# A change to a kernel

A Trainium2 kernel in raw Bass. Each change is traced through the code before it is run; then its result is given, and at the end why.

## The kernel

This version passes the check below. Parts that the changes do not touch are left out, as marked.

~~~python
from contextlib import ExitStack
import concourse.bass as bass
from concourse import mybir
F32 = mybir.dt.float32
F32R = mybir.dt.float32r
I32 = mybir.dt.int32
U32 = mybir.dt.uint32
ALU = mybir.AluOpType
ACT = mybir.ActivationFunctionType
AX = mybir.AxisListType
P = 128
class Chain:
    def __init__(self, eng, sem):
        self.eng, self.sem, self.n = eng, sem, 0
    def done(self, ins):
        self.n += 1
        ins.then_inc(self.sem, 1)
    def wait(self):
        self.eng.wait_ge(self.sem, self.n)
QUADS = 4
def attention_plan():
    plan = []
    for b in range(2):
        plan += [("k", b, i) for i in range(3)] + [("q", b, i) for i in range(2)]
        if b:
            plan += [("av", 3, part) for part in range(8)]
        q0 = b * QUADS
        plan += [("v", b, 0), ("max", q0, 0), ("v", b, 1), ("max", q0, 1), ("v", b, 2), ("max", q0, 2),
                 ("max", q0, 3), ("row", q0)]
        for q in range(q0, q0 + QUADS):
            for kt in range(9):
                plan.append(("st", q, kt))
                if q > q0 and kt >= 1:
                    plan.append(("av", q - 1, kt - 1))
                if q + 1 < q0 + QUADS:
                    if kt in (0, 2, 3, 5):
                        plan.append(("max", q + 1, (0, 2, 3, 5).index(kt)))
                    if kt == 7:
                        plan.append(("row", q + 1))
                done = q - 2 if q % 2 else q - 1
                if q in (3, 4, 7):
                    if kt == 2:
                        plan.append(("turn", done))
                    if kt in (4, 6):
                        plan.append(("out", done, kt // 2 - 2))
    plan += [("av", 7, part) for part in range(8)] + [("turn", 7), ("out", 7, 0), ("out", 7, 1)]
    return plan
def av_part(part):
    return [divmod(n, 9) for n in range(part * 9 // 2, (part + 1) * 9 // 2)]
def xattn_moe(nc, x, ctx_in, ln_m_g, ln_m_b, ln_l_g, ln_l_b, Wq, Wkv, Wout, group_c, expert_c, e_bias,
              wg, wu, wd, sg, su, sd, out):
    B, S, D = x.shape
    CT = ctx_in.shape[1]
    INNER = Wq.shape[1]
    DH = 64
    H = INNER // DH
    HP = H // 2
    DT = D // P
    QT_N = S // P
    NT = B * QT_N
    NTOK = B * S
    KEYS = S + CT
    KT_N = QT_N + 1
    G, E = group_c.shape[0], expert_c.shape[0]
    TOPG, TOPK = G // 2, 4
    PER_G = E // G
    HID = wg.shape[2]
    HT = HID // P
    CAP = max(1, int(NTOK / E * TOPK * 1.25))
    CTL = -(-CAP // P)
    CROWS = -(-CAP // CTL)
    CAP_TILES = [(c, min(CROWS, CAP - c)) for c in range(0, CAP, CROWS)]
    SLOTS = E * CAP
    ROWS = NTOK + CAP
    EPS = 1e-5
    GE = G + E
    JOBS_A = B * DT * 2 + DT + DT
    PLAN = attention_plan()
    RING = [ev for ev in PLAN if ev[0] in ("k", "q", "v", "row", "turn", "out")]
    JOB = {ev: n for n, ev in enumerate(RING)}
    JOBS_HP = len(RING)
    J_HT = JOBS_A + HP * JOBS_HP
    J_SHARED = J_HT + NT // 4 * DT
    J_EXPERT = J_SHARED + NT
    assert JOBS_A % 2 == JOBS_HP % 2 == J_SHARED % 2 == J_EXPERT % 2 == 0
    NCHUNK = NTOK // 512
    HI_HP = 10
    WPIECES = 4
    tbl = nc.dram_tensor("slot_table", [SLOTS + NTOK * TOPK, 2], I32, kind="Internal").ap()
    hrows = nc.dram_tensor("h_rows", [ROWS, D], F32, kind="Internal").ap()
    acc = nc.dram_tensor("acc_rows", [ROWS, D], F32, kind="Internal").ap()
    with ExitStack() as stack:
        def sb(name, shape, dt=F32):
            return stack.enter_context(nc.sbuf_tensor(name, shape, dt))
        def sem(name):
            return stack.enter_context(nc.semaphore(name))
# ... lines 97 to 102 left out
        W = DT * HID
        R_KV, R_REST = 2 * DT * B * KEYS, 6 * W + 2 * HT * 512
        arena_r = sb("arena_r", [P, R_KV + R_REST], F32R)
        arena = sb("arena", [P, 6 * W + 4 * CTL * D + 4 * D + 4 * 512])
        def carver(mem, start=0):
            at = [start]
            def carve(words, pattern=None, **dims):
                at[0] += words
                part = mem[:, at[0] - words:at[0]]
                return part.rearrange(pattern, **dims) if pattern else part
            return carve
        carve = carver(arena_r)
        kvT_hi, kvT_lo = (carve(DT * B * KEYS, "p (k n) -> p k n", k=DT) for _ in range(2))
        k1, k2 = ([carve(KEYS + 1) for _ in range(2)] for _ in range(2))
        q1, q2 = ([carve(S) for _ in range(2)] for _ in range(2))
        w_hi, w_lo = (carve(DT * 2 * P, "p (k c n) -> p k c n", k=DT, c=2) for _ in range(2))
        neg = [carve(P) for _ in range(2)]
        carve = carver(arena)
        probsT = carve(2 * KT_N * 512, "p (a k n) -> p a k n", a=2, k=KT_N)
        vals = carve(KT_N * 2 * (DH + 1), "p (k h n) -> p k h n", k=KT_N, h=2)
        w_hp = carve(DT * 3 * P, "p (k c n) -> p k c n", k=DT, c=3)
        o_sb, oT = (carve(4 * P, "p (t n) -> p t n", t=4) for _ in range(2))
        carve = carver(arena_r)
        ws_hi, ws_lo = [None, carve(3 * W)], [None, carve(3 * W)]
        xe_hi, xe_lo = (carve(DT * CAP, "p (k n) -> p k n", k=DT) for _ in range(2))
        carve = carver(arena_r, R_KV)
        ws_hi[0], ws_lo[0] = carve(3 * W), carve(3 * W)
        hid_hi, hid_lo = (carve(HT * 512, "p (k n) -> p k n", k=HT) for _ in range(2))
        carve = carver(arena)
# ... lines 132 to 136 left out
        def gate_up(w, i):
            return w[:, i * W:(i + 1) * W].rearrange("p (k n) -> p k n", k=DT)
        def down_of(w):
            return w[:, 2 * W:3 * W].rearrange("p (k n) -> p k n", k=HT)
        carve = carver(arena, 6 * W)
# ... lines 142 to 147 left out
        ident = sb("ident", [P, P])
# ... lines 149 to 155 left out
        cen = sb("cen", [GE, D])
        cstat = sb("cstat", [GE, 4])
        cT = sb("cT", [P, DT, GE])
# ... lines 159 to 163 left out
        rinv = sb("rinv", [P, 4])
# ... lines 165 to 174 left out
        before = sb("before", [P, NT, E])
# ... lines 176 to 182 left out
        ROWK = [slice(0, DH), slice(DH, P)]
        OTHER = [slice(DH, P), slice(0, DH)]
        MROW = [slice(DH, DH + 4), slice(0, 4)]
# ... lines 186 to 188 left out
        ps_m = stack.enter_context(nc.psum_tensor("ps_m", [P, 3, 512], F32))
        ps_st = stack.enter_context(nc.psum_tensor("ps_st", [P, 2, 512], F32))
        ps_o = stack.enter_context(nc.psum_tensor("ps_o", [P, 512], F32))
        ps_t = [stack.enter_context(nc.psum_tensor(f"ps_t{i}", [P, 512], F32)) for i in range(2)]
# ... lines 193 to 197 left out
        w_in = sem("w_in")
# ... lines 199 to 207 left out
        z_ready = sem("z_ready")
        job_ready = [sem(f"job_ready{i}") for i in range(2)]
        job_free = [sem(f"job_free{i}") for i in range(2)]
# ... lines 211 to 213 left out
        pair_hi = sem("pair_hi")
        w_split = sem("w_split")
        w_hi_ready = sem("w_hi_ready")
# ... lines 217 to 219 left out
        st_ready = sem("st_ready")
        exp_done = sem("exp_done")
        o_ready = sem("o_ready")
        o_free = sem("o_free")
        rinv_ready = sem("rinv_ready")
# ... lines 225 to 256 left out
        def bank_free(eng, j, more=0):
            eng.wait_ge(job_free[j % 2], j // 2 + 1 + more)
        def job_done(eng, j, more=0):
            eng.wait_ge(job_free[j % 2], j // 2 + 2 + more)
        def job_filled(eng, j, more=0):
            eng.wait_ge(job_ready[j % 2], j // 2 + 1 + more)
        block = stack.enter_context(nc.Block())
        @block.sync
        def _(sp):
# ... lines 266 to 279 left out
            sp.dma_start(tbl[0:SLOTS, :].rearrange("(e c) w -> e (c w)", e=E),
                         tinit[:, :, :].rearrange("e c w -> e (c w)")).then_inc(init_out, 16)
            def load_pair(hp):
                for i, (w, col) in enumerate(((Wq, 0), (Wkv, 0), (Wkv, INNER))):
                    sp.dma_start(w_hp[:, :, i, :],
                                 w[:, bass.ds(hp * P + col, P)].rearrange("(k p) n -> p k n", p=P))\
                      .then_inc(w_in, 16)
            load_pair(0)
            with sp.Fori(0, HP - 1) as hp:
                job_filled(sp, JOBS_A + JOB["v", B - 1, 2], hp * (JOBS_HP // 2))
                load_pair(hp + 1)
            def load_weights(slot, gate, up, down):
                for i, w in enumerate((gate, up, down)):
                    sp.dma_start(w_raw[slot][:, i * W:(i + 1) * W].rearrange("p (k n) -> p k n", n=w.shape[-1]),
                                 w).then_inc(ew_in[slot], 16)
            def of_expert(w, e):
                return w[bass.ds(e, 1)].rearrange("o (k p) n -> p (o k) n", p=P)
# ... lines 297 to 311 left out
            def load_ids(dst, e, done):
                sp.dma_start(dst[0:CROWS, 0:CTL - 1, :],
                             tbl[bass.ds(e * CAP, (CTL - 1) * CROWS), :].rearrange("(c p) w -> p c w", p=CROWS))\
                  .then_inc(done, 16)
                lo, rows = CAP_TILES[-1]
                sp.dma_start(dst[0:rows, CTL - 1, :], tbl[bass.ds(e * CAP + lo, rows), :]).then_inc(done, 16)
            def feed(par, turn, weights):
                e = turn * 2 + par
                sp.wait_ge(job_ready[1], (J_EXPERT // 2 - 2 + 1) + e)
                load_ids(ids_g[:, par], e, idg_in[par])
                if weights:
                    sp.wait_ge(w_lo_done, e * WPIECES)
                    load_weights((par + 1) % 2, *(of_expert(w, e) for w in (wg, wu, wd)))
                sp.wait_ge(ysb_free, e + 1)
                load_ids(ids_s[:, par], e, ids_in[par])
# ... lines 327 to 385 left out
            def gather(par, turn):
                pool.wait_ge(hrows_out, 16 * (NT // 4))
                pool.wait_ge(idg_in[par], turn * 32 + 32)
                pool.sem_inc(pool_step, 1)
                for c, (_, rows) in enumerate(CAP_TILES):
                    pool.indirect_dma_start(
                        out=xg[par][0:rows, c, :], out_offset=None, in_=hrows[:, :],
                        in_offset=bass.IndirectOffsetOnAxis(ap=ids_g[0:rows, par, c, 0:1].bitcast(U32), axis=0))\
                        .then_inc(rows_in[par], 16)
# ... lines 395 to 417 left out
        def _(pe):
            pe.wait_ge(consts, 2)
            j = 0
            for b in range(B):
                pe.wait_ge(z_ready, b + 1)
                for k in range(DT):
                    for half in range(2):
                        bank_free(pe, j)
                        for i in range(4):
                            mm = pe.transpose(ps_t[j % 2][:, i * P:(i + 1) * P],
                                              z_sb[:, b * QT_N + half * 4 + i, k * P:(k + 1) * P], ident[:, :])
                        mm.then_inc(job_ready[j % 2], 1)
                        j += 1
            pe.wait_ge(z_ready, B + 1)
            for k in range(DT):
                bank_free(pe, j)
                for b in range(B):
                    mm = pe.transpose(ps_t[j % 2][:, b * P:b * P + CT], zc_sb[:, b, k * P:(k + 1) * P],
                                      ident[0:CT, 0:CT])
                mm.then_inc(job_ready[j % 2], 1)
                j += 1
            pe.wait_ge(z_ready, B + 2)
            for k in range(DT):
                bank_free(pe, j)
                pe.transpose(ps_t[j % 2][:, 0:GE], cen[:, k * P:(k + 1) * P], ident[0:GE, 0:GE])\
                  .then_inc(job_ready[j % 2], 1)
                j += 1
# ... lines 445 to 447 left out
            def product(ps, pairs):
                for n, (a, m) in enumerate(pairs):
                    mm = pe.matmul(ps, a, m, start=(n == 0), stop=(n == len(pairs) - 1))
                return mm
            def split_pairs(a_hi, a_lo, m_hi, m_lo):
                return [(a_hi, m_hi), (a_hi, m_lo), (a_lo, m_hi)]
# ... lines 454 to 457 left out
            with pe.Fori(0, HP) as hp:
                more = hp * (JOBS_HP // 2)
                pe.wait_ge(w_in, hp * 48 + 48)
                pe.wait_ge(w_split, hp + 1)
                for ev in PLAN:
                    kind, a = ev[0], ev[1]
                    if ev in JOB:
                        jn = JOBS_A + JOB[ev]
                        bank = ps_t[jn % 2]
                        bank_free(pe, jn, more)
                    if kind in "kq":
                        lo, w = ((0, 512), (512, 512), (S, CT))[ev[2]]
# ... lines 470 to 473 left out
                        else:
                            pairs = [p for k in range(DT)
                                     for p in split_pairs(w_hi[:, k, c, :], w_lo[:, k, c, :],
                                                          kvT_hi[:, k, lo:lo + w], kvT_lo[:, k, lo:lo + w])]
                        product(bank[:, 0:w], pairs).then_inc(job_ready[jn % 2], 1)
                    if kind == "v":
                        for s_, t in enumerate(((0, 1, 2, 3), (4, 5, 6, 7), (8,))[ev[2]]):
                            rows = P if t < QT_N else CT
                            lo = a * KEYS + t * P
                            mm = product(bank[0:rows, s_ * P:(s_ + 1) * P],
                                         [(kvT[:, k, lo:lo + rows], w_hp[:, k, 2, :]) for k in range(DT)])
                        mm.then_inc(job_ready[jn % 2], 1)
                    if kind == "max":
                        b, h, half = a // QUADS, a % 2, a % QUADS // 2
                        if a % QUADS == 0 and ev[2] == 0:
                            for i in range(2):
                                job_done(pe, JOBS_A + JOB["q", b, i], more)
                        pe.wait_ge(max_done, hp * (8 * 4) + a * 4 + ev[2] + 1)
                        c = half * 512 + ev[2] * P
                        for lo, w in ((0, 512), (512, 512), (S, CT + 1)):
                            mm = pe.matmul(scores_m[:, lo:lo + w], q1[h][ROWK[h], c:c + P],
                                           k1[h][ROWK[h], lo:lo + w], start=True, stop=True)
                        mm.then_inc(max_ready, 1)
                    if kind == "row":
                        pe.wait_ge(max_done, hp * (8 * 4) + a * 4 + 4 + 1)
                        pe.matmul(bank[:, :], neg[a % 2], ident4[:, :, :].rearrange("p a n -> p (a n)"),
                                  start=True, stop=True).then_inc(job_ready[jn % 2], 1)
                    if kind == "st":
                        b, h, c, kt = a // QUADS, a % 2, a % QUADS // 2 * 512, ev[2]
                        if kt == 0:
                            job_done(pe, JOBS_A + JOB["row", a], more)
                        if kt == 0 and a % QUADS == 0:
                            pe.wait_ge(copies_in[b], hp * 64 + 64)
                        n = a * 9 + kt
                        pe.wait_ge(exp_done, hp * 72 + n + 1)
                        rows = P if kt < QT_N else CT
                        r = slice(kt * P, kt * P + rows)
# ... lines 511 to 514 left out
                    if kind == "av":
                        if ev[2] == 0:
                            pe.wait_ge(o_free, hp * 8 + a + 1)
                            pe.wait_ge(exp_done, hp * 72 + a * 9 + 9 + 2)
                            job_done(pe, JOBS_A + JOB["v", a // QUADS, 2], more)
                        for qt, kt in av_part(ev[2]):
                            rows = P if kt < QT_N else CT
                            mm = pe.matmul(ps_o[:, qt * (DH + 1):(qt + 1) * (DH + 1)],
                                           probsT[0:rows, a % 2, kt, qt * P:(qt + 1) * P],
                                           vals[0:rows, kt, a % 2, :], start=(kt == 0), stop=(kt == KT_N - 1))
                        if ev[2] == 7:
                            mm.then_inc(o_ready, 1)
                    if kind == "turn":
                        pe.wait_ge(o_free, hp * 8 + a + 2)
                        for t in range(4):
                            mm = pe.transpose(bank[:, t * P:(t + 1) * P], o_sb[:, t, :], ident[:, :])
                        mm.then_inc(job_ready[jn % 2], 1)
                    if kind == "out":
                        if ev[2] == 0:
                            job_done(pe, JOBS_A + JOB["turn", a], more)
                        for i in range(2):
                            mm = pe.matmul(bank[:, i * D:(i + 1) * D], oT[:, ev[2] * 2 + i, :],
                                           wout_sb[:, bass.ds(hp, 1), :].rearrange("p o n -> p (o n)"),
                                           start=True, stop=True)
                        mm.then_inc(job_ready[jn % 2], 1)
            j = J_HT
            def turn_h(g):
                nonlocal j
                pe.wait_ge(h_ready, g + 1)
                for k in range(DT):
                    bank_free(pe, j)
                    for i in range(4):
                        mm = pe.transpose(ps_t[j % 2][:, i * P:(i + 1) * P],
                                          h_sb[:, g * 4 + i, k * P:(k + 1) * P], ident[:, :])
                    mm.then_inc(job_ready[j % 2], 1)
                    j += 1
            for g in range(NT // 4):
# ... lines 552 to 566 left out
            def up(slot, width, x_hi, x_lo, g0):
                for ht in range(HT):
                    pe.wait_ge(gu_free, g0 + ht + 1)
                    c = slice(ht * P, (ht + 1) * P)
                    for i, bank in enumerate((ps_m, ps_st)):
                        w_h, w_l = gate_up(ws_hi[slot], i), gate_up(ws_lo[slot], i)
                        mm = product(bank[:, ht % 2, 0:width],
                                     [p for k in range(DT)
                                      for p in split_pairs(w_h[:, k, c], w_l[:, k, c], x_hi(k), x_lo(k))])
                    mm.then_inc(gu_ready, 1)
            def down_pairs(slot, lo, rows):
                d_h, d_l = down_of(ws_hi[slot]), down_of(ws_lo[slot])
                return [p for k in range(HT)
                        for p in split_pairs(hid_hi[:, k, lo:lo + rows], hid_lo[:, k, lo:lo + rows],
                                             d_h[:, k, :], d_l[:, k, :])]
# ... lines 582 to 591 left out
            def turn_rows(par, turn):
                pe.wait_ge(rows_in[par], turn * (16 * CTL) + 16 * CTL)
                for k in range(DT):
                    jj = J_EXPERT + par * DT + k
                    bank_free(pe, jj, turn * DT)
                    for c, (lo, rows) in enumerate(CAP_TILES):
                        mm = pe.transpose(ps_t[jj % 2][:, lo:lo + rows], xg[par][0:rows, c, k * P:(k + 1) * P],
                                          ident[0:rows, 0:rows])
                    mm.then_inc(job_ready[jj % 2], 1)
            def expert_up(par, turn):
                e = turn * 2 + par
                pe.wait_ge(w_lo_done, e * WPIECES + 2 * WPIECES)
                for k in range(DT):
                    job_done(pe, J_EXPERT + par * DT + k, turn * DT)
                up((par + 1) % 2, CAP, lambda k: xe_hi[:, k, :], lambda k: xe_lo[:, k, :],
                   NCHUNK * HT + turn * (2 * HT) + par * HT)
            def expert_down(par, turn):
                y0 = turn * (2 * CTL) + par * CTL
                pe.wait_ge(hid_done, NCHUNK * HT + turn * (2 * HT) + par * HT + HT + 2)
                for c, (lo, rows) in enumerate(CAP_TILES):
                    pe.wait_ge(ysb_ready, y0 + c + 1)
                    product(ey_bank[(par * CTL + c) % 2][0:rows, 0:D], down_pairs((par + 1) % 2, lo, rows))\
                        .then_inc(ey_ready, 1)
# ... lines 615 to 629 left out
        def _(dve):
# ... lines 631 to 639 left out
            def spread(src, sts, lo, n, rows=P):
                for t in range(n):
                    seq.done(dve.bn_stats(sts[0:rows, t, :], src[0:rows, t, :]))
                seq.wait()
                for t in range(n):
                    ins = dve.bn_aggr(mv[0:rows, lo + t, :], sts[0:rows, t, :])
                    seq.done(ins)
                seq.wait()
            def normed(dst, src, lo, n, rows=P):
                seq.done(dve.reciprocal(rstd[0:rows, lo:lo + n], std[0:rows, lo:lo + n]))
                seq.wait()
                for t in range(n):
                    seq.done(dve.tensor_scalar(dst[0:rows, t, :], src[0:rows, t, :], mv[0:rows, lo + t, 0:1],
                                               rstd[0:rows, lo + t:lo + t + 1], ALU.subtract, ALU.mult))
                seq.wait()
# ... lines 655 to 705 left out
            for k in range(DT):
                jj = B * DT * 2 + DT + k
                job_filled(dve, jj)
                dve.tensor_copy(cT[:, k, :], ps_t[jj % 2][:, 0:GE]).then_inc(job_free[jj % 2], 1)
            dve.wait_ge(pair_consts, 1)
            seq.done(dve.tensor_copy(ident4[:, :, :], ident[:, :].unsqueeze(1).broadcast_to([P, 4, P])))
            seq.done(dve.memset(vals[:, :, :, DH:DH + 1], 1.0))
            seq.wait()
            dve.sem_inc(ones_ready, 1)
            dve.wait_ge(w_in, 48)
            with dve.Fori(0, HP) as hp:
                more = hp * (JOBS_HP // 2)
                dve.wait_ge(w_hi_ready, hp + 1)
                dve.tensor_tensor(w_lo[:, :, :, :], w_hp[:, :, 0:2, :], w_hi[:, :, :, :].bitcast(F32), ALU.subtract)\
                   .then_inc(w_split, 1)
                for ev in PLAN:
                    kind, a = ev[0], ev[1]
                    if ev in JOB:
                        jn = JOBS_A + JOB[ev]
                        bank, free = ps_t[jn % 2], job_free[jn % 2]
                    if kind in "kq":
                        lo, w = ((0, 512), (512, 512), (S, CT))[ev[2]]
                        dve.wait_ge(pair_hi, hp * HI_HP + a * 5 + (ev[2] if kind == "k" else 3 + ev[2]) + 1)
                        for h in range(2):
# ... lines 730 to 732 left out
                            else:
                                ins = dve.scalar_tensor_tensor(q2[h][ROWK[h], lo:lo + w], bank[ROWK[h], 0:w],
                                                               DH ** -0.5, q1[h][ROWK[h], lo:lo + w].bitcast(F32),
                                                               ALU.mult, ALU.subtract)
                        ins.then_inc(free, 1)
                    if kind == "v":
                        t, n = ((0, 4), (4, 4), (8, 1))[ev[2]]
                        rows = P if t < QT_N else CT
                        job_filled(dve, jn, more)
                        dve.tensor_copy(vals[0:rows, t:t + n, :, 0:DH],
                                        bank[0:rows, 0:n * P].rearrange("p (t h d) -> p t h d", t=n, h=2))\
                           .then_inc(free, 1)
                    if kind == "max":
                        dve.wait_ge(max_ready, hp * 32 + a * 4 + ev[2] + 1)
                        c = MROW[a % 2].start + ev[2]
                        dve.tensor_reduce(neg[a % 2][:, c:c + 1], scores_m[:, 0:KEYS], AX.X, ALU.max, negate=True)\
                           .then_inc(max_done, 1)
                    if kind == "row":
# ... lines 751 to 753 left out
                        dve.tensor_tensor(q2[a % 2][r, c:c + 512], bank[r, :],
                                          mask4[r, :, :].rearrange("p a n -> p (a n)"), ALU.mult).then_inc(free, 1)
                    if kind == "av" and ev[2] == 7:
                        o = ps_o[:, 0:4 * (DH + 1)].rearrange("p (t n) -> p t n", t=4)
                        dve.wait_ge(o_ready, hp * 8 + a + 1)
                        dve.reciprocal(rinv[:, :], o[:, :, DH]).then_inc(rinv_ready, 1)
                        dve.wait_ge(rinv_ready, hp * 8 + a + 1)
                        dve.tensor_tensor(o_sb[:, :, (a % 2) * DH:(a % 2 + 1) * DH], o[:, :, 0:DH],
                                          rinv[:, :].unsqueeze(2).broadcast_to([P, 4, DH]), ALU.mult)\
                           .then_inc(o_free, 1)
                    if kind == "out":
                        t = a // QUADS * QT_N + a % QUADS // 2 * 4 + ev[2] * 2
                        job_filled(dve, jn, more)
                        dve.tensor_tensor(x_sb[:, t:t + 2, :], x_sb[:, t:t + 2, :],
                                          bank[:, :].rearrange("p (t n) -> p t n", t=2), ALU.add).then_inc(free, 1)
            def weights_lo(slot, idx, piece):
                c = slice(piece * 3 * W // WPIECES, (piece + 1) * 3 * W // WPIECES)
                dve.wait_ge(w_hi_done, idx + 1)
                dve.tensor_tensor(ws_lo[slot][:, c], w_raw[slot][:, c], ws_hi[slot][:, c].bitcast(F32),
                                  ALU.subtract).then_inc(w_lo_done, 1)
            job_done(dve, J_HT - 2)
            job_done(dve, J_HT - 1)
# ... lines 776 to 807 left out
            def top4(src, width):
                for t in range(NT):
                    seq.done(dve.max(top8[:, t, :], src[:, t, 0:width]))
                seq.wait()
                for t in range(NT):
                    seq.done(dve.max_index(top8i[:, t, :], top8[:, t, :], src[:, t, 0:width]))
                seq.wait()
                seq.done(dve.tensor_copy(topf[:, :, :], top8i[:, :, 0:TOPK]))
                seq.wait()
            def hot(dst, width):
                seq.done(dve.tensor_tensor(dst, topf[:, :, :].unsqueeze(3).broadcast_to([P, NT, TOPK, width]),
                                           iota_e[:, 0:width].unsqueeze(1).unsqueeze(1)
                                           .broadcast_to([P, NT, TOPK, width]), ALU.is_equal))
                seq.wait()
# ... lines 822 to 879 left out
                def low(ht):
                    dve.wait_ge(hid_hi_done, g0 + ht + 1)
                    dve.tensor_tensor(hid_lo[:, ht, 0:width], hid32[ht % 2][:, 0:width],
                                      hid_hi[:, ht, 0:width].bitcast(F32), ALU.subtract).then_inc(hid_done, 1)
# ... lines 884 to 904 left out
            def rows_lo(par, turn):
                for k in range(DT):
                    jn = J_EXPERT + par * DT + k
                    dve.wait_ge(xe_hi_done, turn * (2 * DT) + par * DT + k + 1)
                    dve.tensor_tensor(xe_lo[:, k, :], ps_t[jn % 2][:, 0:CAP], xe_hi[:, k, :].bitcast(F32),
                                      ALU.subtract).then_inc(job_free[jn % 2], 1)
            def expert(par, turn, more=True):
                n = turn * (2 * WPIECES) + (par + 2) * WPIECES
                hidden(NCHUNK * HT + turn * (2 * HT) + par * HT, CAP,
                       (lambda ht: weights_lo(par, n + ht, ht)) if more else None)
                if more:
                    rows_lo((par + 1) % 2, turn + par)
# ... lines 917 to 925 left out
        def _(act):
            act.sem_inc(ysb_ready, 2)
            act.wait_ge(consts, 2)
            def root(n, lo, cnt, rows=P):
                act.wait_ge(var_ready, n)
                act.activation(std[0:rows, lo:lo + cnt], mv[0:rows, lo:lo + cnt, 1], ACT.Sqrt, bias=eps[0:rows, :])\
                   .then_inc(std_ready, 1)
# ... lines 933 to 942 left out
            for k in range(DT):
                for b in range(B):
                    c = slice(b * KEYS, (b + 1) * KEYS)
                    act.activation(kvT_hi[:, k, c], kvT[:, k, c], ACT.Copy).then_inc(kv_hi, 1)
            act.preload_act_table(ACT.Exp)
            act.sem_inc(exp_done, 2)
            with act.Fori(0, HP) as hp:
                more = hp * (JOBS_HP // 2)
                act.wait_ge(w_in, hp * 48 + 48)
                act.activation(w_hi[:, :, :, :], w_hp[:, :, 0:2, :], ACT.Copy).then_inc(w_hi_ready, 1)
                for ev in PLAN:
                    kind, a = ev[0], ev[1]
                    if ev in JOB:
                        jn = JOBS_A + JOB[ev]
                        bank = ps_t[jn % 2]
                    if kind in "kq":
                        lo, w = ((0, 512), (512, 512), (S, CT))[ev[2]]
                        job_filled(act, jn, more)
                        for h in range(2):
                            ins = act.activation((k1 if kind == "k" else q1)[h][ROWK[h], lo:lo + w], bank[ROWK[h], 0:w],
                                                 ACT.Copy, scale=1.0 if kind == "k" else DH ** -0.5)
                        ins.then_inc(pair_hi, 1)
                    if kind == "st":
                        n = a * 9 + ev[2]
                        rows = P if ev[2] < QT_N else CT
                        act.wait_ge(st_ready, hp * 72 + n + 1)
                        act.activation(probsT[0:rows, a % 2, ev[2], :], ps_st[0:rows, n % 2, :], ACT.Exp)\
                           .then_inc(exp_done, 1)
                    if kind == "turn":
                        job_filled(act, jn, more)
                        act.activation(oT[:, :, :].rearrange("p t n -> p (t n)"), bank[:, :], ACT.Copy)\
                           .then_inc(job_free[jn % 2], 1)
# ... lines 975 to 977 left out
            for g in range(NT // 4):
                act.wait_ge(h_ready, g + 1)
                for t in range(g * 4, g * 4 + 4):
                    ins = act.activation(sq_junk[:, :], h_sb[:, t, :], ACT.Square, accum_out=ssq[:, t:t + 1])
                    ins.then_inc(act_seq, 1)
                    act.wait_ge(act_seq, 1 + t + 1)
                for k in range(DT):
# ... lines 985 to 988 left out
            def weights_hi(slot, piece):
                c = slice(piece * 3 * W // WPIECES, (piece + 1) * 3 * W // WPIECES)
                act.activation(ws_hi[slot][:, c], w_raw[slot][:, c], ACT.Copy).then_inc(w_hi_done, 1)
# ... lines 992 to 999 left out
                def high(ht):
                    act.wait_ge(gu_free, g0 + ht + 2 + 1)
                    act.activation(hid_hi[:, ht, 0:width], hid32[ht % 2][:, 0:width], ACT.Copy)\
                       .then_inc(hid_hi_done, 1)
# ... lines 1004 to 1014 left out
            def rows_hi(par, turn):
                for k in range(DT):
                    jn = J_EXPERT + par * DT + k
                    job_filled(act, jn, turn * DT)
                    act.activation(xe_hi[:, k, :], ps_t[jn % 2][:, 0:CAP], ACT.Copy).then_inc(xe_hi_done, 1)
# ... lines 1020 to 1043 left out
_INS = ['x', 'ctx_1024', 'L0_xattn_ln_m_g', 'L0_xattn_ln_m_b', 'L0_xattn_ln_l_g', 'L0_xattn_ln_l_b', 'L0_xattn_Wq',
        'L0_xattn_Wkv', 'L0_xattn_Wout', 'L0_ffn_group_centroids', 'L0_ffn_expert_centroids', 'L0_ffn_bias',
        'L0_ffn_wg', 'L0_ffn_wu', 'L0_ffn_wd', 'L0_ffn_sg', 'L0_ffn_su', 'L0_ffn_sd']
def kernel(**inputs):
# ... lines 1048 to 1053 left out
    for name in _INS:
        a = _np.ascontiguousarray(inputs[name])
        arrays[f"in_{name}_dram"] = a
        args.append(nc.dram_tensor(f"in_{name}_dram", a.shape, _mybir.dt.from_np(a.dtype), kind="ExternalInput").ap())
    out = nc.dram_tensor("out_0_dram", inputs['x'].shape, F32, kind="ExternalOutput").ap()
# ... lines 1059 to 1062 left out
~~~

## The check

Each version is built for the chip and then run in the instruction-level simulator with its race detector on. The run must end, and the outputs must be finite and agree with the reference within bounds. A version can fail by a data race, a semaphore race, a deadlock, NaN or inf, wrong values, a read of memory that it has not written, or a refusal by the build. The simulator fills memory that was never written with NaN and refuses most reads of bytes that still belong to an earlier tile.

## Change 1, to the kernel above

~~~diff
--- before.py
+++ after.py
@@ -18,35 +18,46 @@
     def wait(self):
         self.eng.wait_ge(self.sem, self.n)
 QUADS = 4
+KEY_TILES = 9
+PROJECT = [("k", 0), ("k", 1), ("q", 0), ("q", 1), ("k", 2)]
 def attention_plan():
-    plan = []
+    def projections(b, before=None):
+        events = []
+        for n, (kind, i) in enumerate(PROJECT):
+            events.append((kind, b, i))
+            if before is not None:
+                events += [("av", before, part) for part in ((0, 1), (2, 3), (4, 5), (6,), (7, 8))[n]]
+        q0 = b * QUADS
+        events += [("v", b, 0), ("max", q0, 0), ("v", b, 1), ("max", q0, 1), ("v", b, 2), ("max", q0, 2)]
+        if before is not None:
+            events += [("out", before, 0), ("out", before, 1)]
+        return events + [("max", q0, 3)]
+    loop = []
     for b in range(2):
-        plan += [("k", b, i) for i in range(3)] + [("q", b, i) for i in range(2)]
+        q0 = b * QUADS
         if b:
-            plan += [("av", 3, part) for part in range(8)]
-        q0 = b * QUADS
-        plan += [("v", b, 0), ("max", q0, 0), ("v", b, 1), ("max", q0, 1), ("v", b, 2), ("max", q0, 2),
-                 ("max", q0, 3), ("row", q0)]
+            loop += [(ev, 0) for ev in projections(b, q0 - 1)]
+        loop.append((("row", q0), 0))
         for q in range(q0, q0 + QUADS):
-            for kt in range(9):
-                plan.append(("st", q, kt))
-                if q > q0 and kt >= 1:
-                    plan.append(("av", q - 1, kt - 1))
+            for kt in range(KEY_TILES):
+                loop.append((("st", q, kt), 0))
+                if q > q0:
+                    loop.append((("av", q - 1, kt), 0))
                 if q + 1 < q0 + QUADS:
-                    if kt in (0, 2, 3, 5):
-                        plan.append(("max", q + 1, (0, 2, 3, 5).index(kt)))
+                    if kt in (0, 1, 3, 5):
+                        loop.append((("max", q + 1, (0, 1, 3, 5).index(kt)), 0))
                     if kt == 7:
-                        plan.append(("row", q + 1))
-                done = q - 2 if q % 2 else q - 1
-                if q in (3, 4, 7):
-                    if kt == 2:
-                        plan.append(("turn", done))
-                    if kt in (4, 6):
-                        plan.append(("out", done, kt // 2 - 2))
-    plan += [("av", 7, part) for part in range(8)] + [("turn", 7), ("out", 7, 0), ("out", 7, 1)]
-    return plan
-def av_part(part):
-    return [divmod(n, 9) for n in range(part * 9 // 2, (part + 1) * 9 // 2)]
+                        loop.append((("row", q + 1), 0))
+                if q == q0 + 3 and kt in (2, 4):
+                    loop.append((("out", q - 2, kt // 2 - 1), 0))
+                if q == 7 and kt == 6:
+                    loop.append((("w", 0), 1))
+    last = 2 * QUADS - 1
+    loop += [(ev, 0 if ev[1] == last else 1) for ev in projections(0, last)]
+    before = [("w", 0)] + projections(0)
+    ring = [ev for ev in before if ev[0] in ("k", "q", "v")] + [("out", last, 0), ("out", last, 1)]
+    ring += [ev for ev, ahead in loop if ev[0] in ("k", "q", "v", "row", "out") and ev not in ring]
+    return [(ev, 0) for ev in before], loop, ring
 def xattn_moe(nc, x, ctx_in, ln_m_g, ln_m_b, ln_l_g, ln_l_b, Wq, Wkv, Wout, group_c, expert_c, e_bias,
               wg, wu, wd, sg, su, sd, out):
     B, S, D = x.shape
@@ -74,12 +85,13 @@
     ROWS = NTOK + CAP
     EPS = 1e-5
     GE = G + E
-    JOBS_A = B * DT * 2 + DT + DT
-    PLAN = attention_plan()
-    RING = [ev for ev in PLAN if ev[0] in ("k", "q", "v", "row", "turn", "out")]
-    JOB = {ev: n for n, ev in enumerate(RING)}
+    JOBS_A = B * DT * 2 + DT
+    BEFORE, LOOP, RING = attention_plan()
+    LAST = [item for item in LOOP if item[1] == 0]
     JOBS_HP = len(RING)
-    J_HT = JOBS_A + HP * JOBS_HP
+    J_CEN = JOBS_A + 8
+    J_HT = JOBS_A + HP * JOBS_HP + 2
+    assert DT == 2 and KT_N == KEY_TILES
     J_SHARED = J_HT + NT // 4 * DT
     J_EXPERT = J_SHARED + NT
     assert JOBS_A % 2 == JOBS_HP % 2 == J_SHARED % 2 == J_EXPERT % 2 == 0
@@ -103,7 +115,7 @@
         W = DT * HID
         R_KV, R_REST = 2 * DT * B * KEYS, 6 * W + 2 * HT * 512
         arena_r = sb("arena_r", [P, R_KV + R_REST], F32R)
-        arena = sb("arena", [P, 6 * W + 4 * CTL * D + 4 * D + 4 * 512])
+        arena = sb("arena", [P, max(6 * W + 4 * CTL * D + 4 * D + 4 * 512, 2 * KT_N * (512 + P) + DT * 3 * P + 2 * 512)])
         def carver(mem, start=0):
             at = [start]
             def carve(words, pattern=None, **dims):
@@ -119,9 +131,9 @@
         neg = [carve(P) for _ in range(2)]
         carve = carver(arena)
         probsT = carve(2 * KT_N * 512, "p (a k n) -> p a k n", a=2, k=KT_N)
-        vals = carve(KT_N * 2 * (DH + 1), "p (k h n) -> p k h n", k=KT_N, h=2)
+        vals = carve(KT_N * 2 * P, "p (k h n) -> p k h n", k=KT_N, h=2)
         w_hp = carve(DT * 3 * P, "p (k c n) -> p k c n", k=DT, c=3)
-        o_sb, oT = (carve(4 * P, "p (t n) -> p t n", t=4) for _ in range(2))
+        oT, rinv = (carve(512) for _ in range(2))
         carve = carver(arena_r)
         ws_hi, ws_lo = [None, carve(3 * W)], [None, carve(3 * W)]
         xe_hi, xe_lo = (carve(DT * CAP, "p (k n) -> p k n", k=DT) for _ in range(2))
@@ -161,7 +173,6 @@
         cstats = sb("cstats", [CT, B, 6])
         std = sb("std", [P, NT + B])
         rstd = sb("rstd", [P, NT + B])
-        rinv = sb("rinv", [P, 4])
         ssq = sb("ssq", [P, NT])
         rnorm = sb("rnorm", [P, NT])
         sq_junk = sb("sq_junk", [P, D])
@@ -254,6 +265,11 @@
         ysb_free = sem("ysb_free")
         add_out = sem("add_out")
         final_out = sem("final_out")
+        def job_of(ev, last=False):
+            j = JOBS_A + RING.index(ev)
+            if ev[:2] == ("out", 2 * QUADS - 1):
+                j += JOBS_HP - (8 if last else 0)
+            return j
         def bank_free(eng, j, more=0):
             eng.wait_ge(job_free[j % 2], j // 2 + 1 + more)
         def job_done(eng, j, more=0):
@@ -286,7 +302,7 @@
                       .then_inc(w_in, 16)
             load_pair(0)
             with sp.Fori(0, HP - 1) as hp:
-                job_filled(sp, JOBS_A + JOB["v", B - 1, 2], hp * (JOBS_HP // 2))
+                job_filled(sp, job_of(("v", B - 1, 2)), hp * (JOBS_HP // 2))
                 load_pair(hp + 1)
             def load_weights(slot, gate, up, down):
                 for i, w in enumerate((gate, up, down)):
@@ -436,12 +452,6 @@
                                       ident[0:CT, 0:CT])
                 mm.then_inc(job_ready[j % 2], 1)
                 j += 1
-            pe.wait_ge(z_ready, B + 2)
-            for k in range(DT):
-                bank_free(pe, j)
-                pe.transpose(ps_t[j % 2][:, 0:GE], cen[:, k * P:(k + 1) * P], ident[0:GE, 0:GE])\
-                  .then_inc(job_ready[j % 2], 1)
-                j += 1
             assert j == JOBS_A
             job_done(pe, j - 2)
             job_done(pe, j - 1)
@@ -455,17 +465,18 @@
             pe.wait_ge(pair_consts, 1)
             pe.wait_ge(ones_ready, 1)
             pe.wait_ge(wout_in, 16)
-            with pe.Fori(0, HP) as hp:
-                more = hp * (JOBS_HP // 2)
-                pe.wait_ge(w_in, hp * 48 + 48)
-                pe.wait_ge(w_split, hp + 1)
-                for ev in PLAN:
+            def attend(events, pair, last=False):
+                for ev, ahead in events:
                     kind, a = ev[0], ev[1]
-                    if ev in JOB:
-                        jn = JOBS_A + JOB[ev]
+                    hp = pair + ahead
+                    more = hp * (JOBS_HP // 2)
+                    if ev in RING:
+                        jn = job_of(ev, last)
                         bank = ps_t[jn % 2]
                         bank_free(pe, jn, more)
                     if kind in "kq":
+                        if ev == ("k", 0, 0):
+                            pe.wait_ge(w_split, hp + 1)
                         lo, w = ((0, 512), (512, 512), (S, CT))[ev[2]]
                         lo += a * KEYS
                         c = int(kind == "k")
@@ -486,8 +497,8 @@
                     if kind == "max":
                         b, h, half = a // QUADS, a % 2, a % QUADS // 2
                         if a % QUADS == 0 and ev[2] == 0:
-                            for i in range(2):
-                                job_done(pe, JOBS_A + JOB["q", b, i], more)
+                            job_done(pe, job_of(("q", b, 1)), more)
+                            job_done(pe, job_of(("k", b, 2)), more)
                         pe.wait_ge(max_done, hp * (8 * 4) + a * 4 + ev[2] + 1)
                         c = half * 512 + ev[2] * P
                         for lo, w in ((0, 512), (512, 512), (S, CT + 1)):
@@ -501,10 +512,10 @@
                     if kind == "st":
                         b, h, c, kt = a // QUADS, a % 2, a % QUADS // 2 * 512, ev[2]
                         if kt == 0:
-                            job_done(pe, JOBS_A + JOB["row", a], more)
+                            job_done(pe, job_of(("row", a)), more)
                         if kt == 0 and a % QUADS == 0:
                             pe.wait_ge(copies_in[b], hp * 64 + 64)
-                        n = a * 9 + kt
+                        n = a * KT_N + kt
                         pe.wait_ge(exp_done, hp * 72 + n + 1)
                         rows = P if kt < QT_N else CT
                         r = slice(kt * P, kt * P + rows)
@@ -513,30 +524,36 @@
                                                           (k2[h][kr, r], q2[h][kr, c:c + 512])])\
                             .then_inc(st_ready, 1)
                     if kind == "av":
-                        if ev[2] == 0:
+                        kt = ev[2]
+                        if kt == 0:
                             pe.wait_ge(o_free, hp * 8 + a + 1)
-                            pe.wait_ge(exp_done, hp * 72 + a * 9 + 9 + 2)
-                            job_done(pe, JOBS_A + JOB["v", a // QUADS, 2], more)
-                        for qt, kt in av_part(ev[2]):
-                            rows = P if kt < QT_N else CT
-                            mm = pe.matmul(ps_o[:, qt * (DH + 1):(qt + 1) * (DH + 1)],
-                                           probsT[0:rows, a % 2, kt, qt * P:(qt + 1) * P],
-                                           vals[0:rows, kt, a % 2, :], start=(kt == 0), stop=(kt == KT_N - 1))
-                        if ev[2] == 7:
+                            job_done(pe, job_of(("v", a // QUADS, 1)), more)
+                            job_done(pe, job_of(("v", a // QUADS, 2)), more)
+                        pe.wait_ge(exp_done, hp * 72 + a * KT_N + kt + 1 + 2)
+                        rows = P if kt < QT_N else CT
+                        mm = pe.matmul(ps_o[:, :], vals[0:rows, kt, a % 2, :], probsT[0:rows, a % 2, kt, :],
+                                       start=(kt == 0), stop=(kt == KT_N - 1))
+                        if kt == KT_N - 1:
                             mm.then_inc(o_ready, 1)
-                    if kind == "turn":
+                    if kind == "out":
                         pe.wait_ge(o_free, hp * 8 + a + 2)
-                        for t in range(4):
-                            mm = pe.transpose(bank[:, t * P:(t + 1) * P], o_sb[:, t, :], ident[:, :])
-                        mm.then_inc(job_ready[jn % 2], 1)
-                    if kind == "out":
-                        if ev[2] == 0:
-                            job_done(pe, JOBS_A + JOB["turn", a], more)
                         for i in range(2):
-                            mm = pe.matmul(bank[:, i * D:(i + 1) * D], oT[:, ev[2] * 2 + i, :],
+                            c = (ev[2] * 2 + i) * P
+                            mm = pe.matmul(bank[:, i * D:(i + 1) * D], oT[:, c:c + P],
                                            wout_sb[:, bass.ds(hp, 1), :].rearrange("p o n -> p (o n)"),
                                            start=True, stop=True)
                         mm.then_inc(job_ready[jn % 2], 1)
+            pe.wait_ge(w_in, 48)
+            attend(BEFORE, 0)
+            pe.wait_ge(z_ready, B + 2)
+            for k in range(DT):
+                j = J_CEN + k
+                bank_free(pe, j)
+                pe.transpose(ps_t[j % 2][:, 0:GE], cen[:, k * P:(k + 1) * P], ident[0:GE, 0:GE])\
+                  .then_inc(job_ready[j % 2], 1)
+            with pe.Fori(0, HP - 1) as hp:
+                attend(LOOP, hp)
+            attend(LAST, HP - 1, last=True)
             j = J_HT
             def turn_h(g):
                 nonlocal j
@@ -703,29 +720,26 @@
             seq.done(dve.tensor_scalar(cen[:, :], cen[:, :], cstat[:, 3:4], None, ALU.mult))
             seq.wait()
             dve.sem_inc(z_ready, 1)
-            for k in range(DT):
-                jj = B * DT * 2 + DT + k
-                job_filled(dve, jj)
-                dve.tensor_copy(cT[:, k, :], ps_t[jj % 2][:, 0:GE]).then_inc(job_free[jj % 2], 1)
             dve.wait_ge(pair_consts, 1)
             seq.done(dve.tensor_copy(ident4[:, :, :], ident[:, :].unsqueeze(1).broadcast_to([P, 4, P])))
-            seq.done(dve.memset(vals[:, :, :, DH:DH + 1], 1.0))
+            seq.done(dve.memset(vals[:, :, :, :], 1.0))
             seq.wait()
             dve.sem_inc(ones_ready, 1)
-            dve.wait_ge(w_in, 48)
-            with dve.Fori(0, HP) as hp:
-                more = hp * (JOBS_HP // 2)
-                dve.wait_ge(w_hi_ready, hp + 1)
-                dve.tensor_tensor(w_lo[:, :, :, :], w_hp[:, :, 0:2, :], w_hi[:, :, :, :].bitcast(F32), ALU.subtract)\
-                   .then_inc(w_split, 1)
-                for ev in PLAN:
+            def attend(events, pair, last=False):
+                for ev, ahead in events:
                     kind, a = ev[0], ev[1]
-                    if ev in JOB:
-                        jn = JOBS_A + JOB[ev]
+                    hp = pair + ahead
+                    more = hp * (JOBS_HP // 2)
+                    if ev in RING:
+                        jn = job_of(ev, last)
                         bank, free = ps_t[jn % 2], job_free[jn % 2]
+                    if kind == "w":
+                        dve.wait_ge(w_hi_ready, hp + 1)
+                        dve.tensor_tensor(w_lo[:, :, :, :], w_hp[:, :, 0:2, :], w_hi[:, :, :, :].bitcast(F32),
+                                          ALU.subtract).then_inc(w_split, 1)
                     if kind in "kq":
                         lo, w = ((0, 512), (512, 512), (S, CT))[ev[2]]
-                        dve.wait_ge(pair_hi, hp * HI_HP + a * 5 + (ev[2] if kind == "k" else 3 + ev[2]) + 1)
+                        dve.wait_ge(pair_hi, hp * HI_HP + a * 5 + PROJECT.index((kind, ev[2])) + 1)
                         for h in range(2):
                             if kind == "k":
                                 ins = dve.tensor_tensor(k1[h][OTHER[h], lo:lo + w], bank[ROWK[h], 0:w],
@@ -739,9 +753,11 @@
                         t, n = ((0, 4), (4, 4), (8, 1))[ev[2]]
                         rows = P if t < QT_N else CT
                         job_filled(dve, jn, more)
-                        dve.tensor_copy(vals[0:rows, t:t + n, :, 0:DH],
-                                        bank[0:rows, 0:n * P].rearrange("p (t h d) -> p t h d", t=n, h=2))\
-                           .then_inc(free, 1)
+                        for h in range(2):
+                            ins = dve.tensor_copy(vals[0:rows, t:t + n, h, ROWK[h]],
+                                                  bank[0:rows, 0:n * P].rearrange("p (t h d) -> p h t d", t=n, h=2)
+                                                  [:, h])
+                        ins.then_inc(free, 1)
                     if kind == "max":
                         dve.wait_ge(max_ready, hp * 32 + a * 4 + ev[2] + 1)
                         c = MROW[a % 2].start + ev[2]
@@ -753,19 +769,25 @@
                         job_filled(dve, jn, more)
                         dve.tensor_tensor(q2[a % 2][r, c:c + 512], bank[r, :],
                                           mask4[r, :, :].rearrange("p a n -> p (a n)"), ALU.mult).then_inc(free, 1)
-                    if kind == "av" and ev[2] == 7:
-                        o = ps_o[:, 0:4 * (DH + 1)].rearrange("p (t n) -> p t n", t=4)
+                    if kind == "av" and ev[2] == KT_N - 1:
+                        own, sums = ROWK[a % 2], OTHER[a % 2]
                         dve.wait_ge(o_ready, hp * 8 + a + 1)
-                        dve.reciprocal(rinv[:, :], o[:, :, DH]).then_inc(rinv_ready, 1)
+                        dve.reciprocal(rinv[own, :], ps_o[sums, :]).then_inc(rinv_ready, 1)
                         dve.wait_ge(rinv_ready, hp * 8 + a + 1)
-                        dve.tensor_tensor(o_sb[:, :, (a % 2) * DH:(a % 2 + 1) * DH], o[:, :, 0:DH],
-                                          rinv[:, :].unsqueeze(2).broadcast_to([P, 4, DH]), ALU.mult)\
-                           .then_inc(o_free, 1)
+                        dve.tensor_tensor(oT[own, :], ps_o[own, :], rinv[own, :], ALU.mult).then_inc(o_free, 1)
                     if kind == "out":
                         t = a // QUADS * QT_N + a % QUADS // 2 * 4 + ev[2] * 2
                         job_filled(dve, jn, more)
                         dve.tensor_tensor(x_sb[:, t:t + 2, :], x_sb[:, t:t + 2, :],
                                           bank[:, :].rearrange("p (t n) -> p t n", t=2), ALU.add).then_inc(free, 1)
+            attend(BEFORE, 0)
+            for k in range(DT):
+                jj = J_CEN + k
+                job_filled(dve, jj)
+                dve.tensor_copy(cT[:, k, :], ps_t[jj % 2][:, 0:GE]).then_inc(job_free[jj % 2], 1)
+            with dve.Fori(0, HP - 1) as hp:
+                attend(LOOP, hp)
+            attend(LAST, HP - 1, last=True)
             def weights_lo(slot, idx, piece):
                 c = slice(piece * 3 * W // WPIECES, (piece + 1) * 3 * W // WPIECES)
                 dve.wait_ge(w_hi_done, idx + 1)
@@ -946,32 +968,32 @@
                     act.activation(kvT_hi[:, k, c], kvT[:, k, c], ACT.Copy).then_inc(kv_hi, 1)
             act.preload_act_table(ACT.Exp)
             act.sem_inc(exp_done, 2)
-            with act.Fori(0, HP) as hp:
-                more = hp * (JOBS_HP // 2)
-                act.wait_ge(w_in, hp * 48 + 48)
-                act.activation(w_hi[:, :, :, :], w_hp[:, :, 0:2, :], ACT.Copy).then_inc(w_hi_ready, 1)
-                for ev in PLAN:
+            def attend(events, pair, last=False):
+                for ev, ahead in events:
                     kind, a = ev[0], ev[1]
-                    if ev in JOB:
-                        jn = JOBS_A + JOB[ev]
-                        bank = ps_t[jn % 2]
+                    hp = pair + ahead
+                    if kind == "w":
+                        act.wait_ge(w_in, hp * 48 + 48)
+                        act.activation(w_hi[:, :, :, :], w_hp[:, :, 0:2, :], ACT.Copy).then_inc(w_hi_ready, 1)
                     if kind in "kq":
+                        jn = job_of(ev, last)
                         lo, w = ((0, 512), (512, 512), (S, CT))[ev[2]]
-                        job_filled(act, jn, more)
+                        job_filled(act, jn, hp * (JOBS_HP // 2))
                         for h in range(2):
-                            ins = act.activation((k1 if kind == "k" else q1)[h][ROWK[h], lo:lo + w], bank[ROWK[h], 0:w],
+                            ins = act.activation((k1 if kind == "k" else q1)[h][ROWK[h], lo:lo + w],
+                                                 ps_t[jn % 2][ROWK[h], 0:w],
                                                  ACT.Copy, scale=1.0 if kind == "k" else DH ** -0.5)
                         ins.then_inc(pair_hi, 1)
                     if kind == "st":
-                        n = a * 9 + ev[2]
+                        n = a * KT_N + ev[2]
                         rows = P if ev[2] < QT_N else CT
                         act.wait_ge(st_ready, hp * 72 + n + 1)
                         act.activation(probsT[0:rows, a % 2, ev[2], :], ps_st[0:rows, n % 2, :], ACT.Exp)\
                            .then_inc(exp_done, 1)
-                    if kind == "turn":
-                        job_filled(act, jn, more)
-                        act.activation(oT[:, :, :].rearrange("p t n -> p (t n)"), bank[:, :], ACT.Copy)\
-                           .then_inc(job_free[jn % 2], 1)
+            attend(BEFORE, 0)
+            with act.Fori(0, HP - 1) as hp:
+                attend(LOOP, hp)
+            attend(LAST, HP - 1, last=True)
             jj = J_HT
             for g in range(NT // 4):
                 root(roots + g + 1, g * 4, 4)
~~~

### Trace

1. Hunks in order.
- Plan: `attention_plan` now returns `BEFORE`, `LOOP` and `RING`, with an `ahead` of 0 or 1; projections run k0, k1, q0, q1, k2; `turn` and `av_part` go.
- Constants: `JOBS_A`, `J_CEN`, `J_HT`.
- SBUF: `arena` size, `vals` padded to 128 columns per head, `oT` and `rinv` carved, `o_sb` and the old `rinv` removed.
- `job_of` replaces `JOB`, also in SP's `load_pair` wait.
- PE: `cen` transposes move after `BEFORE`; `attend`; `av` is one matmul per key tile into all of `ps_o`; `out` reads `oT`.
- DVE: `cT` copies move, full memset of `vals`, `w` event, two-head `v` copy, transposed normalisation.
- ACT: `w` event, `attend`, no `turn`.

2. Ring numbering. `before` gives indices 0-7 (k0 k1 q0 q1 k2 v0 v1 v2), then `out 7` gets 8, 9. The loop adds rows 0-3 at 10-13, `out 1` at 14, 15, the b=1 projections at 16-23, `out 3` at 24, 25, rows 4-7 at 26-29, `out 5` at 30, 31. JOBS_HP is 32.
`JOBS_A` is 2*2*2+2 = 10, even. In trip hp, projections with ahead 1 become 32-39 relative to hp, `out 7` becomes 8+32 = 40, 41, and the next trip's row 0 is 10+32 = 42. No gap.
Before trip 0 the slots 8, 9 are filled by `J_CEN = JOBS_A + 8`. In `LAST`, `j += JOBS_HP - 8` makes `out 7` 32, 33, right after 31. `J_HT = JOBS_A + HP*32 + 2` follows. All even shifts keep bank parity.

3. Does `LAST` keep the right events? Items with ahead 0: `0 if ev[1] == last else 1` keeps only `av 7` and `out 7` of the last projections, and `("w", 0)` is dropped. For trip HP-2, ahead 1 events belong to pair HP-1. Every pair therefore gets one `w`, ten projections and 32 maxima.

4. Bank counts. Job 10 needs `job_free[0] >= 6`: the initial one plus jobs 0, 2, 4, 6, 8. DVE frees k, q, v, row, out and cen in ring order, since every list is the same. ACT no longer frees anything in attention, and the `turn` job it freed is gone with its PE producer and both of its waits.

5. Does the changed projection order break `pair_hi`? ACT increments per event in list order, and DVE waits on `PROJECT.index((kind, ev[2])) + 1`: q0 is 3, k2 is 5, matching. The max gate waits q1 (index 3) and k2 (index 4), one per bank; in-order frees cover 0-2. For b=1 these are 19 and 20. The issuer of the `copies_in` DMAs is left out, so whether it counts `pair_hi` after three or after five events cannot be seen; only a wait for the k part alone would be hurt.

6. Weights. SP reloads `w_hp` after `job_filled(sp, job_of(("v", B - 1, 2)), ...)`, PE's last read of that pair. ACT's `w` at q=7, kt=6 waits `w_in >= (hp+1)*48 + 48`, so it runs after that reload and thus after all k and q matmuls that read `w_hi`. DVE writes `w_lo` after `w_hi_ready`, and PE waits `w_split >= hp + 1` at `("k", 0, 0)`. PE's direct read of `w_hp` for `v` follows through w_in, w_hi_ready and w_split. DVE's dropped `w_in` wait is covered by the same chain. No cycle: SP's trigger lies far before q=7.

7. `av`. Wait `exp_done >= hp*72 + a*9 + kt + 3`; exp n leaves the count at 2+n+1, so it is exact. `av(q-1, kt)` comes after `st(q, kt)`, whose exps need only n-2, so ACT can always progress.
`vals[0:rows, kt, h, :]` is [rows,128] and `probsT` is [rows,512]; the output is [128,512] fp32, one bank. `start` is at kt 0 and `stop` at kt 8, and within attention no other group touches `ps_o`.
The gate waits v1 (6) and v2 (7), both banks, which also covers v0 (5).

8. Could `probsT` be overwritten early? Exp for a=q waits on `st_ready` of `st(q, kt)`, issued after all of `av(q-2)`: for q=4 that is av 2 during q=3, for q=5 av 3 in the projections, for next-pair q=1 av 7 in the projections. The Trainium skill's TensorE page says matmuls start and complete in program order, so that increment implies the reads ended.

9. Could `vals` be overwritten early? All parts of `av(before)` stand before `("v", b, 0)`, so the v matmul's `job_ready` implies they completed. DVE's own list also waits `o_ready` first. The copy destination [rows,n,64] matches `"p (t h d) -> p h t d"` followed by `[:, h]`. Only the second copy carries the increment; VectorE is strict FIFO, so it covers the first.

10. Normalisation. For even a, columns 0-63 of `vals` hold values and 64-127 ones, so `ps_o` rows 0-63 are the transposed output and 64-127 the sums, replicated. `reciprocal(rinv[own, :], ps_o[sums, :])` shifts 64 partitions, as the printed `k1[h][OTHER[h]]` from `bank[ROWK[h]]` does. The multiply has one PSUM and one SBUF input, which satisfies the PSUM page's one-PSUM-input rule, and `rinv_ready` is waited between the two, as the VectorE page demands for a same-engine read after write. Odd a mirrors this. The ones survive: after the memset only `ROWK[h]` columns are written.

11. `oT` is a single buffer. Is it overwritten while `out` reads it? `out(1, 1)` stands at q=3 kt 4 and `av(2, 8)` at kt 8; DVE passes `job_filled` of `out(1, 1)` before normalising a=2. `out 3` stands before row 4, `out 5` at q=7 kt 2 and 4 before `av(6, 8)`, and `out 7` before the next row 0. Forward, PE waits `o_free >= hp*8 + a + 2`, meaning a+1 normalisations. `ps_o` reuse waits `o_free >= hp*8 + a + 1`; the initial increment lies in lines left out, but the formula is the old one.
The token map `t` and `c = (ev[2]*2 + i)*P` agree, and row order (h d) matches the `Wout` rows.

12. Other write-after-read pairs. ACT writes next-pair `k1` after `job_filled` of a k matmul issued after `st(7, 8)`. DVE overwrites `neg[a % 2]` after having waited the row job of a-2. `scores_m` is guarded by `max_done`, in list order across pairs because ahead 1 uses hp+1.

13. Moved `cen`. PE waits `z_ready, B + 2`, which DVE signals before its `attend(BEFORE, 0)`. PE reaches J_CEN after `BEFORE`, and DVE likewise; `ones_ready` comes earlier on DVE. No circular wait.

14. Space. Offsets: `probsT` 0-9216, `vals` to 11520, `w_hp` to 12288, `oT` and `rinv` to 13312 words, which the `max` covers. HID and CTL are not printed, so the total cannot be formed; growth, if any, is small. Which later buffers lie in `arena`, and what their loads wait on, is left out; J_HT-1 is still the last `out`, and DVE waits J_HT-2 and J_HT-1 through it.

15. Operands with integer hp. `LAST` uses `bass.ds(HP - 1, 1)` with an int; `load_pair(0)` already does so.

16. Weighing: no printed line yields a fault. The riskiest new access is the direct DVE write of `oT`, which PE reads as weights; it is closed by `pe.wait_ge(o_free, hp * 8 + a + 2)` and by the DVE list order of `out` before the next normalisation. Doubt remains over the unseen copy waits and the space total. The forecast is a pass.

Verdict before the run: it passes the check (chance of passing: 82 in 100).

### Result

The version passed the check.

## Why change 1 passed

A near version failed with a data race:

~~~text
RaceCondition: Single-core race (core 0)
READ(arena) without proper synchronization with prior op WRITE(arena) which is Activation instruction #754, but this READ is only synchronized with Activation instructions through #753.
Prior Instruction I-4791 : ACT Activation wait:S[st_ready]>=575 out=[dt.float32@arena_set+8192:[[13312, 128], [1, 512]]] in=[dt.float32@ps_st_set:[[1024, 128], [1, 512]], 0, 1, 0] func=ActivationFunctionType.Exp  update:S[exp_done]++1
[cut]
~~~

From that version to this one:

~~~diff
--- before.py
+++ after.py
@@ -530,6 +530,5 @@
                             job_done(pe, job_of(("v", a // QUADS, 1)), more)
                             job_done(pe, job_of(("v", a // QUADS, 2)), more)
-                        if kt in (0, KT_N - 1):
-                            pe.wait_ge(exp_done, hp * 72 + a * KT_N + kt + 1 + 2)
+                        pe.wait_ge(exp_done, hp * 72 + a * KT_N + kt + 1 + 2)
                         rows = P if kt < QT_N else CT
                         mm = pe.matmul(ps_o[:, :], vals[0:rows, kt, a % 2, :], probsT[0:rows, a % 2, kt, :],
~~~

The place that could most easily have broken is PE's read of `probsT` in the new `av` event. ACT writes one key tile per `st`, and PE now consumes key tiles one at a time, so each matmul needs its own tile's exp. The line that keeps it right is `pe.wait_ge(exp_done, hp * 72 + a * KT_N + kt + 1 + 2)`, run for every `kt`: `exp_done` starts at 2 and exp number n of the pair raises it to hp*72 + n + 3.

The near version waited only at `kt` 0 and 8. For the tiles between, in the tail of `LAST` after `st(7, 8)`, which has no k or q events whose bank waits would follow later ACT work, PE held only what `st` implied: `st` n waits `exp_done >= hp * 72 + n + 1`, that is exp n-2. When part 7 of head 7 is issued with no later `st`, the newest such wait is the one of `st(7, 8)`, n = 71, covering exp 69.

The message fits exactly. It names the Exp that waits `st_ready` 575 and writes at offset 8192 = 16*512, slot a%2 = 1, key tile 7, so exp n = 70. The READ is synchronised only through the ACT instruction before it, #753. The message does not print the reader; it is likely the `av(7, 7)` matmul. The rule, from the code and message: a read on PE must be ordered after ACT's write of that very tile, as by a wait for its increment, or for that of a later one, made by PE or by an engine whose later increment PE waits for (as with `w_hi_ready` and `w_split`).

The trace in hindsight. Step 7 decided it: "exp n leaves the count at 2+n+1, so it is exact", which is the very wait the near version thinned out. Step 16 ranked the `oT` write as the riskiest access; the near version's failure shows the `probsT` read to be at least as exposed, though step 7 had closed it. Steps 5, 11 and 14 left doubts resting on left-out lines: the `copies_in` issuer, the initial `o_free` increment and the space total. The pass settles these for the build and the simulator only; a chip was not run.

To carry over. When a consumer is split from one pass over a finished buffer into one matmul per tile, check that each tile's read waits for that tile's own producer count, above all after the last `st`, whose wait had covered earlier tiles in passing.
